# A change to a kernel

A Trainium2 kernel in Tile for eight cores. Each change is traced through the code before it is run; then its result is given, and at the end why.

## The inputs

From the reference program:

~~~python
kernel_name = 'mk_rec_standalone_d1_rec_r8_cb001e'
_drawn_inputs = setup_float32
def setup_float32(seed: int=0):
    np.random.seed(seed)
    _w = jnp.asarray
    def _rec_inputs():
        import jax
        import jax.numpy as jnp
        _rk = jax.random.key(0)
        r_inputs = -0.000849101 + 1.0004 * jax.random.normal(jax.random.fold_in(_rk, 1), (512, 39, 16), jnp.float32)
        return r_inputs
    r_inputs = _rec_inputs()
    def _L0_rec_setup():
        import jax, jax.numpy as jnp
        import numpy as np
        B, F0, D = (256, 39, 16)
        LAYER_SIZES = [128, 128, 128]
        key = jax.random.key(0)
        ks = jax.random.split(key, 1 + 2 * len(LAYER_SIZES))
        inputs = jax.random.normal(ks[0], (B, F0, D), dtype=jnp.float32)
        out = {'inputs': inputs}
        field_nums = [F0]
        for i, size in enumerate(LAYER_SIZES):
            fk = field_nums[-1]
            fan_in = F0 * fk
            scale = np.sqrt(2.0 / (fan_in + size)).astype(np.float32)
            out[f'w{i}'] = jax.random.normal(ks[1 + 2 * i], (F0, fk, size), dtype=jnp.float32) * scale
            out[f'b{i}'] = jnp.zeros((size,), dtype=jnp.float32)
            field_nums.append(size // 2)
        return out
    _L0_rec_all = _L0_rec_setup()
    _L0_rec_in = {k: v for k, v in _L0_rec_all.items() if k in ('w0', 'w1', 'w2', 'b0', 'b1', 'b2')}
    del _L0_rec_all
    return {'r_inputs': r_inputs, 'L0_rec_w0': _L0_rec_in['w0'], 'L0_rec_w1': _L0_rec_in['w1'], 'L0_rec_w2': _L0_rec_in['w2'], 'L0_rec_b0': _L0_rec_in['b0'], 'L0_rec_b1': _L0_rec_in['b1'], 'L0_rec_b2': _L0_rec_in['b2']}
def setup_float32(seed=0):
    import zlib
    import numpy as np
    out = dict(_drawn_inputs(seed))
    spreads = {'L0_rec_b0': (0.0, 0.1), 'L0_rec_b1': (0.0, 0.1), 'L0_rec_b2': (0.0, 0.1)}
    factors = {}
    for name, (base, spread) in spreads.items():
        noise = np.random.default_rng([zlib.crc32(name.encode()), seed]).standard_normal(out[name].shape)
        drawn = base * np.exp(spread * noise) if base else spread * noise
        out[name] = jnp.asarray(drawn.astype(out[name].dtype))
    for name, factor in factors.items():
        out[name] = (out[name] * factor).astype(out[name].dtype)
    return out
def setup_inputs():
    return {k: jnp.asarray(v).astype(jnp.bfloat16) for k, v in setup_float32(0).items()}
~~~

## The kernel

This version passes the check below.

~~~python
from contextlib import ExitStack
import concourse.bass as bass
import ml_dtypes
import numpy as np
from concourse import mybir
BF = mybir.dt.bfloat16
F32 = mybir.dt.float32
ALU = mybir.AluOpType
ACTF = mybir.ActivationFunctionType
AX = mybir.AxisListType
EQ = ALU.is_equal
BLOC = 64
NC = 4
NS = 12
NB = BLOC // NC
N = NB * 16
H = BLOC // 2
FIELDS = [list(range(a, a + 15, 2)) for a in (0, 1, 16, 17)] + [list(range(31, 39))]
XA, XB = 0, 2
def pair4(p, g):
    if p < 112:
        return 32 + p // 16, 2 * (p % 16) + g
    e, i = divmod(p - 112, 7)
    return 32 + i, 32 + (i + 2 * e + g) % 7
def input_shard_spec():
    return {"r_inputs": (("core_a", "core_b", "hbm"), None, None)}
def tables():
    tab, tab2 = np.zeros((39, 7, 128), np.float32), np.zeros((49, 5, 128), np.float32)
    for p in range(128):
        kl, h8 = divmod(p, 8)
        for g in range(2):
            tab[2 * kl + g, XA + g, p] = 1
        for t in range(5):
            tab[FIELDS[t][h8], XB + t, p] = t < 4 or h8 > 0
        for g in range(2 * (p < 126)):
            i, j = pair4(p, g)
            tab2[i, 0, p] = tab2[j, 1 + g, p] = 1
            if j >= 32:
                tab2[7 * (i - 32) + j - 32, 3 + g, p] = tab2[7 * (j - 32) + i - 32, 3 + g, p] = 1
    return [t.reshape(len(t), -1).astype(ml_dtypes.bfloat16) for t in (tab, tab2)]
def kernel(tc, ins, outs):
    nc = tc.nc
    x, out = ins["r_inputs"], outs[0]
    w0, w1, w2 = ins["L0_rec_w0"], ins["L0_rec_w1"], ins["L0_rec_w2"]
    bs = [ins["L0_rec_b0"], ins["L0_rec_b1"], ins["L0_rec_b2"]]
    t1, t2 = tables()
    tab_d = nc.inline_tensor(t1)
    tab2_d = nc.inline_tensor(t2)
    with tc.sbuf_pool(name="c", bufs=1) as cp, tc.sbuf_pool(name="zp", bufs=6) as zp, \
            tc.tile_pool(name="dr", bufs=1, space=bass.MemoryType.DRAM) as dr, \
            tc.tile_pool(name="pz", bufs=3, space=bass.MemoryType.PSUM) as pz, \
            tc.tile_pool(name="pb", bufs=4, space=bass.MemoryType.PSUM) as pb, \
            tc.tile_pool(name="ps", bufs=1, space=bass.MemoryType.PSUM) as ps, \
            tc.manual_schedule():
        xA = cp.tile([128, NB, 16], BF, name="xA")
        xB = cp.tile([128, NB, 16], BF, name="xB")
        tab = cp.tile([128, 7 * 128], BF, name="tab")
        tab2 = cp.tile([128, 5 * 128], BF, name="tab2")
        spr = cp.tile([128, 4, 16, 8], BF, name="spr")
        xs = dr.tile([42, H * 16], BF, name="xs")
        w0s = cp.tile([128, 5, 2, 128], BF, name="w0s")
        wT = cp.tile([128, 2, 128], BF, name="wT")
        w4p = [cp.tile([128, 2, 128], BF, name=f"w4p{i}") for i in range(2)]
        w0c = cp.tile([128, 3, 128], BF, name="w0c")
        w4 = cp.tile([128, 2, 128], BF, name="w4")
        bb = cp.tile([128, 3], BF, name="bb")
        bias = cp.tile([128, 3], F32, name="bias")
        wl = [cp.tile([128, 5, 4, 128], BF, name=f"wl{i}") for i in range(2)]
        xb = cp.tile([128, 2, 5, 2 * N], BF, name="xb")
        xa = cp.tile([128, 2, 2, 2 * N], BF, name="xa")
        y4 = cp.tile([128, 2, 2 * N], BF, name="y4")
        a4 = cp.tile([128, 2, 2, 2 * N], BF, name="a4")
        r = [cp.tile([128, BLOC, 16], BF, name=f"r{i}") for i in range(3)]
        xk = [cp.tile([128, 2, 4, 2 * N], BF, name=f"xk{i}") for i in range(2)]
        S = [cp.tile([128, 192], BF, name=f"S{i}") for i in range(3)]
        one = cp.tile([128, 1], BF, name="one")
        ident = cp.tile([128, 128], BF, name="ident")
        idm = cp.tile([128, 16, 8], BF, name="idm")
        mask = cp.tile([128, 1], F32, name="mask")
        pre = cp.tile([1, 1], BF, name="pre")
        idmf = idm[:].rearrange("p k h -> p (k h)")
        def cols(c):
            return slice(c * N, (c + 1) * N)
        def at(tile, s, c):
            return tile[:, c // 2, s, (c % 2) * N:(c % 2 + 1) * N]
        def fields(w, t):
            f = FIELDS[t]
            return w[f[0]:f[-1] + 1:f[1] - f[0]]
        def ldw0(eng, t):
            if t in (1, 3):
                eng.dma_start(out=w0s[:, t, 1], in_=fields(w0, t)[:, 1:32:2, :].rearrange("h k s -> k h s"))
            else:
                eng.dma_start(out=w0s[:, t].rearrange("p g s -> p (g s)"),
                              in_=fields(w0, t)[:, 0:32, :].rearrange("h (k g) s -> k h (g s)", g=2))
        def ldwT(eng, i):
            eng.dma_start(out=wT[:, i], in_=w0[1:32:2, 16 * i:16 * i + 15:2, :])
        def ldw(eng, i, t):
            eng.dma_start(out=wl[i][:, t].rearrange("p g s -> p (g s)"),
                          in_=fields((w1, w2)[i], t).rearrange("h (k g) s -> k h (g s)", g=4))
        lo, hi, both = slice(0, N), slice(N, 2 * N), slice(0, 2 * N)
        def zero_fill(eng, t):
            eng.memset(t.bitcast(F32), 0.0)
        def ldbias(eng, i):
            eng.dma_start(out=bb[:, i:i + 1], in_=bs[i][:].rearrange("(s o) -> s o", o=1))
        nc.vector.memset(one[:], 1.0)
        zero_fill(nc.gpsimd, xA[:].rearrange("p b d -> p (b d)"))
        zero_fill(nc.vector, tab[:])
        zero_fill(nc.vector, xB[:].rearrange("p b d -> p (b d)"))
        zero_fill(nc.vector, tab2[:])
        zero_fill(nc.vector, w0c[:].rearrange("p g s -> p (g s)"))
        nc.sync.dma_start(out=xA[0:39], in_=x[0:NB].rearrange("b h d -> h b d"))
        nc.sync.dma_start(out=tab[0:39], in_=tab_d[:, :])
        nc.sync.dma_start(out=tab2[0:49], in_=tab2_d[:, :])
        nc.sync.dma_start(out=xB[0:39], in_=x[NB:H].rearrange("b h d -> h b d"))
        ldw0(nc.sync, 0)
        ldw0(nc.sync, 2)
        nc.sync.dma_start(out=xs[0:39].rearrange("h (b d) -> h b d", d=16), in_=x[H:].rearrange("b h d -> h b d"))
        ldw0(nc.sync, 1)
        ldw0(nc.sync, 3)
        nc.sync.dma_start(out=xs[39:42].rearrange("h (b d) -> h b d", d=16), in_=x[H:, 32:35].rearrange("b h d -> h b d"))
        nc.gpsimd.dma_start(out=w4p[0][0:112].rearrange("p g s -> p (g s)"), in_=w0[32:39, 0:32, :].rearrange("i (m g) s -> i m (g s)", g=2))
        nc.gpsimd.affine_select(out=ident[:], in_=one[:].to_broadcast([128, 128]), pattern=[[-1, 128]], base=0,
                                channel_multiplier=1, compare_op=EQ, fill=0.0)
        for g in range(2):
            nc.gpsimd.dma_start(out=w4p[1][0:112, g], in_=w0[g:32:2, 32:39, :].rearrange("m i s -> i m s"))
        nc.gpsimd.dma_start(out=w0c[0:49, 1], in_=w0[32:39, 32:39, :])
        ldwT(nc.gpsimd, 0)
        ldwT(nc.gpsimd, 1)
        ldbias(nc.gpsimd, 0)
        for t in range(4):
            ldw(nc.gpsimd, 0, t)
        ldbias(nc.gpsimd, 1)
        ldbias(nc.gpsimd, 2)
        zero_fill(nc.vector, y4[96:128, 1])
        zero_fill(nc.vector, a4[96:128, 1].rearrange("p g n -> p (g n)"))
        for t in S:
            zero_fill(nc.vector, t[:])
        nc.scalar.activation(pre[:], one[0:1, :], ACTF.Relu)
        nc.scalar.copy(spr[:], ident[:].rearrange("p (k g) -> p g k", g=4)[:, :, 0:16].unsqueeze(3).to_broadcast([128, 4, 16, 8]))
        nc.vector.tensor_copy(idm[:, :, 1:8], ident[:].rearrange("p (k h) -> p k h", h=8)[:, :, 1:8])
        nc.vector.memset(idm[:, :, 0], 0.0)
        with nc.allow_low_precision("0/1"):
            nc.vector.tensor_reduce(mask[:], idmf, AX.X, ALU.max)
        def busy(n):
            pw = ps.tile([128, 512], F32, name="s")
            for _ in range(n):
                nc.tensor.matmul(pw[:], one[:].to_broadcast([128, 128]), one[:].to_broadcast([128, 512]), start=True, stop=True)
        busy(6)
        def rep(us, q, dst, copy, tab=tab):
            w = q.stop - q.start
            p = pb.tile([128, 512], F32, name="pb")
            for i, u in enumerate(us):
                nc.tensor.matmul(p[:, i * w:(i + 1) * w], tab[:, u:u + 128],
                                 (xB if q.start else xA)[:].rearrange("p b d -> p (b d)"), start=True, stop=True)
            copy(dst, p[:, 0:len(us) * w] if len(us) == 1 else p[:].rearrange("p (u n) -> p u n", u=len(us)))
        act, dve = nc.scalar.copy, nc.vector.tensor_copy
        def rep_xa(c, copy):
            rep((128 * XA, 128 * (XA + 1)), cols(c), at(xa, slice(0, 2), c), copy)
        def rep_xb(c, t, copy):
            rep((128 * (XB + t), 128 * (XB + t + 2)), cols(c), at(xb, slice(t, t + 3, 2), c), copy)
        def rep_x4(c, copy):
            rep((128 * (XB + 4),), cols(c), at(xb, 4, c), copy)
        def rep_y4(c, copy):
            rep((0,), cols(c), y4[:, c // 2, half(c)], copy, tab2)
        def rep_a4(c, copy):
            rep((128, 256), cols(c), at(a4, slice(0, 2), c), copy, tab2)
        def half(c):
            return slice((c % 2) * N, (c % 2 + 1) * N)
        def mult(eng, dst, a, b):
            eng.tensor_tensor(dst, a, b, op=ALU.mult)
        def prod0(p, q, part, eng):
            n = q.stop - q.start
            b, a = xb[:, p, :, q], xa[:, p, :, q]
            zt = zp.tile([128, 2, 2, n] if part == 0 else [128, 2, n], BF, name=f"z{min(part, 1)}_{n}")
            if part == 0:
                mult(eng, zt[:], b[:, 0:3:2].unsqueeze(2).to_broadcast([128, 2, 2, n]), a.unsqueeze(1).to_broadcast([128, 2, 2, n]))
                return [(w0s[:, 2 * i, g], zt[:, i, g]) for i in range(2) for g in range(2)]
            if part == 1:
                mult(eng, zt[:], b[:, 1:4:2], a[:, 1:2].to_broadcast([128, 2, n]))
                return [(w0s[:, 2 * i + 1, 1], zt[:, i]) for i in range(2)]
            mult(eng, zt[:], y4[:, p, q].unsqueeze(1).to_broadcast([128, 2, n]), a4[:, p, :, q])
            return [(w4[:, g], zt[:, g]) for g in range(2)]
        def prod(li, p, q, g0, ng, eng=None):
            n = q.stop - q.start
            t = slice(0, 4) if eng is None else slice(4, 5)
            nt = t.stop - t.start
            zt = zp.tile([128, ng, nt, n], BF, name=f"zt{ng}_{nt}_{n}")
            mult(eng or nc.vector, zt[:], xb[:, p, t, q].unsqueeze(1).to_broadcast([128, ng, nt, n]),
                 xk[li - 1][:, p, g0:g0 + ng, q].unsqueeze(2).to_broadcast([128, ng, nt, n]))
            return [(wl[li - 1][:, t.start + u, g0 + g], zt[:, g, u]) for g in range(ng) for u in range(nt)]
        def mm(z, pairs, first=False, last=False, q=slice(0, None)):
            for i, (w, m) in enumerate(pairs):
                nc.tensor.matmul(z, w, m[:, q], start=first and i == 0, stop=last and i == len(pairs) - 1)
        def relu(z, li, c, n=1):
            nc.scalar.activation(r[li][:, c * NB:(c + n) * NB].rearrange("p b d -> p (b d)"), z[:], ACTF.Relu, bias=bias[:, li:li + 1])
        def spread(li, c, gs=range(4), eng=nc.sync):
            for g in gs:
                eng.dma_start(out=xk[li][:, c // 2, g, half(c)], in_=r[li][g:64:4, c * NB:(c + 1) * NB].rearrange("p b d -> p (b d)").unsqueeze(1).to_broadcast([16, 8, N]))
        def zero():
            return pz.tile([128, N], F32, name="z")
        def dsum(li, c, b0=0):
            lo = 64 if li < 2 else 0
            q = slice(c * NB + b0, c * NB + NB)
            with nc.allow_low_precision("f32 sum of 16, rounded once to the output type"):
                nc.vector.tensor_reduce(S[li][lo:128, q], r[li][lo:128, q], AX.X, ALU.add)
        def asum(li, b):
            lo = 64 if li < 2 else 0
            with nc.allow_low_precision("f32 sum of 16, rounded once to the output type"):
                nc.scalar.activation(r[li][lo:, b], r[li][lo:, b], ACTF.Relu, accum_out=S[li][lo:, b:b + 1])
        def asums(n):
            for _ in range(n):
                asum(*sums.pop(0))
        def drop_spare(i):
            nc.scalar.activation(wl[i][:, 4], wl[i][:, 4], ACTF.Copy, scale=mask[:])
        sums = [(0, b) for b in range(NB, BLOC)] + [(1, b) for b in range(NB, 2 * NB)]
        def spread_pe(c, i, copy):
            p = pb.tile([128, 512], F32, name="pb")
            for g in range(2):
                nc.tensor.matmul(p[:, g * N:(g + 1) * N], spr[:, 2 * i + g].rearrange("p k h -> p (k h)"),
                                 r[0][:, c * NB:(c + 1) * NB].rearrange("p b d -> p (b d)"), start=True, stop=True)
            if i:
                copy(xk[0][:, c // 2, 2 * i:2 * i + 2, half(c)], p[:].rearrange("p (u n) -> p u n", u=2))
            else:
                for g in range(2):
                    copy(xk[0][:, c // 2, g, half(c)], p[:, g * N:(g + 1) * N])
        rep_xb(0, 0, act)
        rep_xa(0, dve)
        rep_xb(0, 1, act)
        rep_y4(0, act)
        rep_a4(0, act)
        a0, a1, a2 = [prod0(0, lo, k, nc.vector) for k in range(3)]
        nc.vector.tensor_tensor(w0s[:, 0:3:2, 1], w0s[:, 0:3:2, 1], wT[:, 0:2], op=ALU.add)
        nc.vector.tensor_copy(bias[:, 0:1], bb[:, 0:1])
        p4 = pb.tile([128, 512], F32, name="pb")
        for i, (u, w) in enumerate(((ident[0:112], w4p[0][0:112]), (ident[0:112], w4p[1][0:112]), (tab2[:, 384:512], w0c[:, 1:3]), (tab2[:, 512:640], w0c[:, 0:2]))):
            nc.tensor.matmul(p4[:, 0:256], u, w.rearrange("p g s -> p (g s)"), start=i == 0, stop=i == 3)
        act(w4[:].rearrange("p g s -> p (g s)"), p4[:, 0:256])
        rep_xb(1, 0, act)
        z0 = zero()
        mm(z0[:], a0[0::2], first=True)
        rep_xa(1, act)
        rep_x4(0, dve)
        mm(z0[:], a2)
        mm(z0[:], a1)
        mm(z0[:], a0[1::2], last=True)
        relu(z0, 0, 0)
        rep_xb(1, 1, act)
        b0 = prod0(0, hi, 0, nc.vector)
        rep_y4(1, dve)
        b1 = prod0(0, hi, 1, nc.vector)
        z1 = zero()
        spread_pe(0, 0, act)
        rep_a4(1, act)
        mm(z1[:], b0, first=True)
        spread_pe(0, 1, act)
        rep_x4(1, act)
        nc.sync.dma_start(out=xa[:, 1].rearrange("p g n -> p (g n)"), in_=xs[0:32].rearrange("(k g) n -> k (g n)", g=2).unsqueeze(1).to_broadcast([16, 8, 4 * N]))
        for a in range(2):
            nc.sync.dma_start(out=xb[:, 1, 2 * a:2 * a + 2].rearrange("p g n -> p (g n)"), in_=xs[16 * a:16 * a + 16].rearrange("(h q) n -> h (q n)", q=2).unsqueeze(0).to_broadcast([16, 8, 4 * N]))
        v = xs[32:42]
        nc.sync.dma_start(out=y4[0:112, 1], in_=xs[32:39].unsqueeze(1).to_broadcast([7, 16, 2 * N]))
        nc.sync.dma_start(out=a4[0:112, 1].rearrange("p g n -> p (g n)"), in_=xs[0:32].rearrange("(m g) n -> m (g n)", g=2).unsqueeze(0).to_broadcast([7, 16, 4 * N]))
        nc.sync.dma_start(out=y4[112:126, 1], in_=xs[32:39].unsqueeze(0).to_broadcast([2, 7, 2 * N]))
        nc.sync.dma_start(out=a4[112:126, 1].rearrange("p g n -> p (g n)"), in_=bass.AP(v.tensor, v.offset, [[4 * N, 2], [2 * N, 7], [1, 4 * N]]))
        ldw(nc.sync, 0, 4)
        mm(z1[:], b1)
        e = [prod(1, 0, lo, 0, 1)]
        b2 = prod0(0, hi, 2, nc.vector)
        e += [prod(1, 0, lo, g, 1) for g in (1, 2)]
        zA = zero()
        mm(zA[:], e[0][:3], first=True)
        mm(z1[:], b2, last=True)
        mm(zA[:], e[0][3:])
        relu(z1, 0, 1)
        spread(0, 1)
        nc.sync.dma_start(out=xb[:, 1, 4], in_=xs[31:39].unsqueeze(0).to_broadcast([16, 8, 2 * N]))
        mm(zA[:], e[1])
        mm(zA[:], e[2])
        e4 = prod(1, 0, lo, 0, 2, nc.gpsimd) + prod(1, 0, lo, 2, 2, nc.gpsimd)
        asums(10)
        for c, q in ((2, lo), (3, hi)):
            k = [prod0(1, q, 0, nc.vector), prod0(1, q, 1, nc.gpsimd)]
            if c == 2:
                e = prod(1, 0, lo, 3, 1)
            k.append(prod0(1, q, 2, nc.vector))
            if c == 3:
                nc.vector.tensor_copy(bias[:, 1:3], bb[:, 1:3])
                ldw(nc.gpsimd, 1, 2)
                spread(0, 2, [3], nc.gpsimd)
            z = zero()
            for w in k:
                mm(z[:], w, first=w is k[0], last=w is k[2])
            relu(z, 0, c)
            if c == 2:
                mm(zA[:], e)
            spread(0, c, range(3 if c == 2 else 4))
            asums(6 if c == 2 else 3)
        mm(zA[:], e4, last=True)
        relu(zA, 1, 0)
        spread(1, 0, (0, 1))
        ldw(nc.sync, 1, 0)
        spread(1, 0, (2, 3))
        ldw(nc.sync, 1, 1)
        asums(9)
        sizes = (64, 32, 16, 16)
        mine = [cp.tile([k, 128], BF, name=f"mine{i}") for i, k in enumerate(sizes)]
        every = [cp.tile([k, 8, 128], BF, name=f"every{i}") for i, k in enumerate(sizes)]
        orow = out[:, :].rearrange("(r b) s -> b r s", r=8)
        stack = ExitStack()
        re = cp.tile([128, NB, 16], BF, name="re")
        Se = cp.tile([128, 16], BF, name="Se")
        def send(cc, i, tp, b0, n, c0):
            act(mine[i][:], tp[0:n, 0:128])
            sem = cc.sems[i]
            inc = cc.remote_dma_broadcast_einops(every[i][:], mine[i][:], remote_sem=sem, repeat="R p f -> S p R f")
            cc.wait_inc(sem, inc, acquire=[every[i][:]])
            nc.sync.dma_start(out=orow[b0:b0 + n, :, c0:c0 + 128], in_=every[i][:])
        def flip(li, b0, n, tp, c0):
            lo = 64 if li < 2 else 0
            nc.tensor.matmul(tp[:, c0:c0 + 128 - lo], S[li][:, b0:b0 + 128], ident[:, lo:128], start=True, stop=True)
        seq = [(1, 1), (1, 2), (1, 3), (2, 0), (2, 1), (2, 2), (2, 3)]
        dsums = [[], [(1, 0)], [], [(1, 2)], [(1, 3)], [(2, 0), (2, 1)], [(2, 2)]]
        for n, (li, c) in enumerate(seq):
            z = zero()
            late = n == 1
            if n < 6:
                w = []
                for g in (0, 2) if n < 3 else (0,):
                    w += prod(li, c // 2, half(c), g, 2 if n < 3 else 4, nc.gpsimd)
                if n < 2:
                    ldw(nc.gpsimd, 1, 3 + n)
            if n == 3:
                dsum(0, 0)
            e = [prod(li, c // 2, half(c), g, 1 if late else 2) for g in (range(4) if late else (0, 2))]
            for k in dsums[n]:
                dsum(*k)
            if n == 6:
                break
            if n == 3:
                e[0] = [e[0][i] for i in (0, 2, 3, 4, 6, 7, 1, 5)]
            mm(z[:], e[0], first=True)
            if n == 5:
                tp = ps.tile([128, 512], F32, name="s")
                flip(0, 0, 64, tp, 0)
                flip(1, 0, 64, tp, 64)
                cc = stack.enter_context(tc.collective(replica_groups=[list(range(8))], shared_outs=[e[:] for e in every], sems=4))
                send(cc, 0, tp, 0, 64, 0)
                w6 = prod(2, 1, hi, 0, 2, nc.gpsimd)
                mm(z[:], e[1][:6])
                e[1] = e[1][6:]
                tp = ps.tile([128, 512], F32, name="s")
                flip(2, 0, 32, tp, 0)
                send(cc, 1, tp, 0, 32, 128)
                w6 += prod(2, 1, hi, 2, 2, nc.gpsimd)
            for p in e[1:]:
                mm(z[:], p)
            mm(z[:], w, last=True)
            relu(z, li, c)
            if li == 1:
                spread(1, c)
            if n in (0, 2):
                drop_spare(n // 2)
            asums((8, 12, 10, 6, 0, 0, 0)[n])
        def last_sum(z, b):
            nc.vector.tensor_scalar(re[:, b].rearrange("p b d -> p (b d)"), z, bias[:, 2:3], 0.0, op0=ALU.add, op1=ALU.max)
            with nc.allow_low_precision("f32 sum of 16, rounded once to the output type"):
                nc.vector.tensor_reduce(Se[:, b], re[:, b], AX.X, ALU.add)
        for b in (slice(0, NS), slice(NS, NB)):
            q = slice(16 * b.start, 16 * b.stop)
            z = zero()
            mm(z[:, q], e[0], first=True, q=q)
            mm(z[:, q], w6[:2], q=q)
            mm(z[:, q], e[1], q=q)
            if b.start == 0:
                tp = ps.tile([128, 512], F32, name="s")
                flip(2, 32, 16, tp, 0)
                send(cc, 2, tp, 32, 16, 128)
            mm(z[:, q], w6[2:], last=True, q=q)
            last_sum(z[:, q], b)
        tp = ps.tile([128, 512], F32, name="s")
        nc.tensor.matmul(tp[0:16, 0:128], Se[:], ident[:], start=True, stop=True)
        send(cc, 3, tp, 48, 16, 128)
        stack.close()
~~~

## The check

Each version is built for the chip and then run in the instruction-level simulator with its race detector on. The run must end, and the outputs must be finite and agree with the reference within bounds. A version can fail by a data race, a semaphore race, a deadlock, NaN or inf, wrong values, a read of memory that it has not written, or a refusal by the build. The simulator fills memory that was never written with NaN and refuses most reads of bytes that still belong to an earlier tile. Tile gives a tile its slot at its first write; tiles of one tag take their slots in the order in which the code first writes them, while other ready work may be reordered; a deadlock over slots is found when the kernel is built. The race detector takes semaphore waits and drains, with what follows from them, as order. Queue order serves between TensorE's matmuls and transposes, except in the row-tile case below; on another engine it does not order a compute instruction's write after an earlier compute instruction's read, whatever the distance. It also counts as data races, when nothing orders them, two engines on one PSUM bank and 32-partition quadrant, reads included; two matmuls from different row tiles of one tiling mode into one bank and quadrant; and two Pool instructions in which different Q7 cores both read or both write the same 16 partitions, the cores being counted from each operand's start partition. A wait on an engine's compute instruction covers its earlier compute instructions. Most reads of SBUF or PSUM bytes last written under another tensor's name are refused, padding included.

## Change 1, to the kernel above

~~~diff
--- before.py
+++ after.py
@@ -61,6 +61,8 @@
         w0s = cp.tile([128, 5, 2, 128], BF, name="w0s")
         wT = cp.tile([128, 2, 128], BF, name="wT")
         w4p = [cp.tile([128, 2, 128], BF, name=f"w4p{i}") for i in range(2)]
+        wF = cp.tile([128, 2, 128], BF, name="wF")
+        wM = cp.tile([128, 3, 128], BF, name="wM")
         w0c = cp.tile([128, 3, 128], BF, name="w0c")
         w4 = cp.tile([128, 2, 128], BF, name="w4")
         bb = cp.tile([128, 3], BF, name="bb")
@@ -130,11 +132,13 @@
         for t in range(4):
             ldw(nc.gpsimd, 0, t)
         ldbias(nc.gpsimd, 1)
-        ldbias(nc.gpsimd, 2)
+        nc.gpsimd.dma_start(out=wF[0:64, 0], in_=w0[0:16:2, 16:31:2, :])
+        nc.gpsimd.dma_start(out=wF[64:128, 1], in_=w0[17:32:2, 1:16:2, :])
         zero_fill(nc.vector, y4[96:128, 1])
         zero_fill(nc.vector, a4[96:128, 1].rearrange("p g n -> p (g n)"))
         for t in S:
             zero_fill(nc.vector, t[:])
+        zero_fill(nc.vector, wF[:].rearrange("p g s -> p (g s)"))
         nc.scalar.activation(pre[:], one[0:1, :], ACTF.Relu)
         nc.scalar.copy(spr[:], ident[:].rearrange("p (k g) -> p g k", g=4)[:, :, 0:16].unsqueeze(3).to_broadcast([128, 4, 16, 8]))
         nc.vector.tensor_copy(idm[:, :, 1:8], ident[:].rearrange("p (k h) -> p k h", h=8)[:, :, 1:8])
@@ -175,6 +179,16 @@
             if part == 0:
                 mult(eng, zt[:], b[:, 0:3:2].unsqueeze(2).to_broadcast([128, 2, 2, n]), a.unsqueeze(1).to_broadcast([128, 2, 2, n]))
                 return [(w0s[:, 2 * i, g], zt[:, i, g]) for i in range(2) for g in range(2)]
+            if part == 3:
+                mult(eng, zt[:], b[:, 2:3].to_broadcast([128, 2, n]), a)
+                return [(wM[:, 1], zt[:, 0]), (w0s[:, 2, 1], zt[:, 1])]
+            if part == 4:
+                mult(eng, zt[:], b[:, 0:2], a[:, 1:2].to_broadcast([128, 2, n]))
+                return [(w0s[:, 0, 1], zt[:, 0]), (wM[:, 2], zt[:, 1])]
+            if part == 5:
+                for u, t, g in ((slice(0, 64), 0, 0), (slice(64, 128), 3, 1)):
+                    mult(eng, zt[u, 0], b[u, t], a[u, g])
+                return [(wM[:, 0], zt[:, 0])]
             if part == 1:
                 mult(eng, zt[:], b[:, 1:4:2], a[:, 1:2].to_broadcast([128, 2, n]))
                 return [(w0s[:, 2 * i + 1, 1], zt[:, i]) for i in range(2)]
@@ -271,6 +285,13 @@
         mm(zA[:], e[0][:3], first=True)
         mm(z1[:], b2, last=True)
         mm(zA[:], e[0][3:])
+        pM = pb.tile([128, 512], F32, name="pb")
+        for i, ops in enumerate((((w0s[0:64, 0, 0], ident[0:64]), (w0s[64:128, 3, 1], ident[64:128])),
+                                 ((w0s[:, 2, 0], ident[:]), (wF[:, 0], ident[:])),
+                                 ((w0s[:, 1, 1], ident[:]), (wF[:, 1], ident[:])))):
+            for j, (w, u) in enumerate(ops):
+                nc.tensor.matmul(pM[:, i * 128:(i + 1) * 128], u, w, start=j == 0, stop=j == 1)
+        act(wM[:].rearrange("p g s -> p (g s)"), pM[:, 0:384])
         relu(z1, 0, 1)
         spread(0, 1)
         nc.sync.dma_start(out=xb[:, 1, 4], in_=xs[31:39].unsqueeze(0).to_broadcast([16, 8, 2 * N]))
@@ -279,17 +300,18 @@
         e4 = prod(1, 0, lo, 0, 2, nc.gpsimd) + prod(1, 0, lo, 2, 2, nc.gpsimd)
         asums(10)
         for c, q in ((2, lo), (3, hi)):
-            k = [prod0(1, q, 0, nc.vector), prod0(1, q, 1, nc.gpsimd)]
+            k = [prod0(1, q, 3, nc.vector), prod0(1, q, 4, nc.gpsimd), prod0(1, q, 5, nc.vector)]
             if c == 2:
                 e = prod(1, 0, lo, 3, 1)
             k.append(prod0(1, q, 2, nc.vector))
             if c == 3:
-                nc.vector.tensor_copy(bias[:, 1:3], bb[:, 1:3])
+                nc.vector.tensor_copy(bias[:, 1:2], bb[:, 1:2])
                 ldw(nc.gpsimd, 1, 2)
                 spread(0, 2, [3], nc.gpsimd)
             z = zero()
+            k = [k[i] for i in ((0, 2, 1, 3) if c == 2 else (0, 2, 3, 1))]
             for w in k:
-                mm(z[:], w, first=w is k[0], last=w is k[2])
+                mm(z[:], w, first=w is k[0], last=w is k[3])
             relu(z, 0, c)
             if c == 2:
                 mm(zA[:], e)
@@ -301,6 +323,7 @@
         ldw(nc.sync, 1, 0)
         spread(1, 0, (2, 3))
         ldw(nc.sync, 1, 1)
+        ldbias(nc.sync, 2)
         asums(9)
         sizes = (64, 32, 16, 16)
         mine = [cp.tile([k, 128], BF, name=f"mine{i}") for i, k in enumerate(sizes)]
@@ -331,6 +354,7 @@
                     ldw(nc.gpsimd, 1, 3 + n)
             if n == 3:
                 dsum(0, 0)
+                nc.vector.tensor_copy(bias[:, 2:3], bb[:, 2:3])
             e = [prod(li, c // 2, half(c), g, 1 if late else 2) for g in (range(4) if late else (0, 2))]
             for k in dsums[n]:
                 dsum(*k)
~~~

### Trace

1. The diff, hunk by hunk.
 - New SBUF tiles wF [128,2,128] and wM [128,3,128], BF, pool "c", bufs=1.
 - `ldbias(nc.gpsimd, 2)` leaves the Pool queue. Two Pool DMAs write `wF[0:64, 0]` and `wF[64:128, 1]`.
 - `zero_fill(nc.vector, wF[...])` is added after the S fills.
 - `prod0` gains parts 3, 4 and 5, tag z1_256 in pool zp.
 - A pM tile, tag "pb" in PSUM, takes six matmuls, and an `act` copies columns 0:384 to wM.
 - The loop over c=2,3 uses parts 3, 4, 5, 2, with a new order of `k` and `last=w is k[3]`; the bias copy narrows to column 1.
 - `ldbias(nc.sync, 2)` comes after the w2 loads on sync.
 - At n == 3 the copy to `bias[:, 2:3]` is added.

2. New space. wF takes 2·128·2 = 512 bytes per partition and wM 768. The growth is small. pM is one bank, and tag "pb" already has four slots. Its first writes follow `rep_x4(1, act)`, and earlier pb tiles are all evacuated by copies already written, so no slot cycle appears.

3. wF's writers, in code order. The code writes `nc.gpsimd.dma_start(out=wF[0:64, 0], in_=w0[0:16:2, 16:31:2, :])`, then the second DMA into `wF[64:128, 1]`, and only after them, past the y4, a4 and S fills, `zero_fill(nc.vector, wF[:]...)`. Does the fill come before or after the data? Tile derives write-after-write order from the order of the code, so the memset waits for both DMAs and then clears all 512 bytes on all 128 partitions. For comparison, xA is filled before `nc.sync.dma_start(out=xA[0:39], ...)`, and y4 is filled before its DMA much later. After the fill nothing writes wF again. Its readers, `(wF[:, 0], ident[:])` and `(wF[:, 1], ident[:])`, read zeros.

4. Do those zeros matter? For p = 8k+h, `w0s[:, 2, 0]` holds w0[16+2h, 2k]. Part 3 multiplies fields 16+2h by 2k with weight wM[:,1], meant to be w0[16+2h,2k] plus, for k<8, the mirror w0[2k,16+2h]. The old part 0 covered the mirror through t=0, g=0 on partitions 64 to 127. Part 5 now takes t=0, g=0 on partitions 0:64 only. So the 64 mirrors come from wF[0:64,0] alone. The same holds for wF[64:128,1]: w0[17+2i,1+2h] replaces the t=3, g=1 weights on partitions 0 to 63, which part 5 leaves out. With zeros, 128 of the 1521 pair weights vanish for chunks 2 and 3. That is about 8 percent of the variance of z, finite and wrong.

5. pM, first pair. `((w0s[0:64, 0, 0], ident[0:64]), (w0s[64:128, 3, 1], ident[64:128]))` with `nc.tensor.matmul(pM[:, i * 128:(i + 1) * 128], u, w, start=j == 0, stop=j == 1)`. For i=0, j=0: stationary `ident[0:64]` is [64,128], moving [64,128], output pM[:,0:128], contraction on partitions 0 to 63. For j=1: contraction on partitions 64 to 127, the same output. K=64 in both, so the array's row tile starts at 0 in one and at 64 in the other, in the same tiling mode. Both write all four quadrants of one bank, at the same columns.

6. Does anything order those two? The Trainium skill's TensorE page says that matmuls placed at different row groups run concurrently in the array. Its PSUM page says different row tiles may not access one bank at the same time, that software must synchronise them, and that such writes raise the collision error. Tile gives two TensorE instructions queue order only, and makes no exception for row tiles. Could the second carry a wait that covers the first? Its operands are w0s[64:128,3,1], loaded by sync, and ident from Pool; neither producer depends on the first matmul. No TensorE instruction or drain lies between them. The pair stays unordered.

7. Other pairs in pM. i=1 and i=2 use `ident[:]` with K=128 over full tiles, one row tile, and queue order serves. `start=True` at i=1 clears the bank's written bits, but i=0's group is finished by then, and data stays. The existing p4 uses ident[0:112], K=112, which exceeds 64 rows and starts at 0, so it is no second row tile. The other matmuls contract 128 rows. Only the i=0 pair splits the rows.

8. w0s beneath pM: `w0s[:, 2, 0]` was not touched by the wT addition, which goes to `w0s[:, 0:3:2, 1]`. `w0s[:,1,1]` and `w0s[:,3,1]` are loaded by `ldw0`; `w0s[64:128,3,1]` is inside that load. wM is written whole by the copy before part 3's matmuls read it.

9. Part 5: `mult(eng, zt[u, 0], b[u, t], a[u, g])` runs for 0:64 and 64:128, each with both inputs starting in the same quadrant, 0 or 2. Together they write all of zt[:,0], the only half returned. Legal and fully written.

10. zp slots: z1_256 gets four tiles per c against six slots. Trip c=3 needs slots held by c=2 tiles, whose matmuls are already written before it and need nothing from c=3. No cycle. The permuted `k` has four elements, k[0] the first and k[3] the last, so the start and stop flags stay whole.

11. Bias column 2: bb column 2 arrives on sync, and the copy at n=3 sits before `relu(z, 2, 0)` of the same trip; `last_sum` comes later. The copy into column 1 precedes `relu(zA, 1, 0)`. Closed by those lines.

12. Ranking. The row-tile pair of step 5 is present on every schedule as adjacent unsynchronised writes, met while the kernel runs, under the detector's own clause. The zeroed wF would spoil values, but it shows only when outputs are compared. The forecast is a reported PSUM race, with wrong values behind it.

Verdict before the run: it fails with a data race (chance of passing: 2 in 100).

### Result

The version failed with a data race.

~~~text
concourse.bass_interp.WorkerRaceCondition: Worker process crashed during simulation: 1 (exit code 1), 2 (exit code 1), 3 (exit code 1), 4 (exit code 1), 5 (exit code 1), 6 (exit code 1), 7 (exit code 1), 8 (exit code 1)
Worker 1 raised bass_rust.PsumBankConflict: PSUM bank conflict (core 0): PE WRITE(pb_310) and the earlier PE WRITE(pb_310) both use PSUM bank 3, partitions 0-31, and nothing orders them: the earlier instruction is PE instruction #110 and engine PE is only synchronized with PE instructions through #78. PSUM collision: two Tensor Engine matmuls from different row tiles (stationary operands at SBUF partitions 0 and 64, tiling mode 64x128) write the same PSUM bank quadrant (partitions 0-127 and 0-127) without ordering. The PE array runs different row tiles of one tiling mode concurrently; on trn2  [cut]
Prior Instruction I-311 :  PE Matmult out=[dt.float32@pb_310_set:[[512, 128], [1, 128]]] in=[dt.bfloat16@w0s_121_set:[[1280, 64], [1, 128]], dt.bfloat16@ident_146_set:[[128, 64], [1, 128]]] start_tensor_calc=True stop_tensor_calc=False tile_size=(64, 128) tile_position=(0, 0) ldweights=False  layer=timed_kernel
Current Instruction I-312 :  PE Matmult out=[dt.float32@pb_310_set:[[512, 128], [1, 128]]] in=[dt.bfloat16@w0s_121_set+82816:[[1280, 64], [1, 128]], dt.bfloat16@ident_146_set+8192:[[128, 64], [1, 128]]] start_tensor_calc=False stop_tensor_calc=True tile_size=(64, 128) tile_position=(64, 0) ldweights=False  layer=timed_kernel
Prior Instruction Traceback:
File "kernel.py", line 293, in kernel
nc.tensor.matmul(pM[:, i * 128:(i + 1) * 128], u, w, start=j == 0, stop=j == 1)
Current Instruction Traceback:
File "kernel.py", line 293, in t
~~~

## Trying a fix

Steps 5 and 6 found this: I-311 and I-312 are the pair at `i` 0, tile positions (0, 0) and (64, 0), both in bank 3. Plain copies can fill `wM[:, 0]` without row tiles. Step 3's late `wF` fill is mended too, by moving it before the loads.

~~~diff
--- before.py
+++ after.py
@@ -111,4 +111,5 @@
         zero_fill(nc.vector, tab2[:])
         zero_fill(nc.vector, w0c[:].rearrange("p g s -> p (g s)"))
+        zero_fill(nc.vector, wF[:].rearrange("p g s -> p (g s)"))
         nc.sync.dma_start(out=xA[0:39], in_=x[0:NB].rearrange("b h d -> h b d"))
         nc.sync.dma_start(out=tab[0:39], in_=tab_d[:, :])
@@ -139,5 +140,4 @@
         for t in S:
             zero_fill(nc.vector, t[:])
-        zero_fill(nc.vector, wF[:].rearrange("p g s -> p (g s)"))
         nc.scalar.activation(pre[:], one[0:1, :], ACTF.Relu)
         nc.scalar.copy(spr[:], ident[:].rearrange("p (k g) -> p g k", g=4)[:, :, 0:16].unsqueeze(3).to_broadcast([128, 4, 16, 8]))
@@ -287,10 +287,11 @@
         mm(zA[:], e[0][3:])
         pM = pb.tile([128, 512], F32, name="pb")
-        for i, ops in enumerate((((w0s[0:64, 0, 0], ident[0:64]), (w0s[64:128, 3, 1], ident[64:128])),
-                                 ((w0s[:, 2, 0], ident[:]), (wF[:, 0], ident[:])),
+        for i, ops in enumerate((((w0s[:, 2, 0], ident[:]), (wF[:, 0], ident[:])),
                                  ((w0s[:, 1, 1], ident[:]), (wF[:, 1], ident[:])))):
             for j, (w, u) in enumerate(ops):
                 nc.tensor.matmul(pM[:, i * 128:(i + 1) * 128], u, w, start=j == 0, stop=j == 1)
-        act(wM[:].rearrange("p g s -> p (g s)"), pM[:, 0:384])
+        act(wM[0:64, 0], w0s[0:64, 0, 0])
+        act(wM[64:128, 0], w0s[64:128, 3, 1])
+        act(wM[:, 1:3].rearrange("p g s -> p (g s)"), pM[:, 0:256])
         relu(z1, 0, 1)
         spread(0, 1)
~~~

The four matmuls left in `pM` all contract 128 rows, so queue order serves. The two copies keep each half on its own partitions, and with the `pM` copy they write all three planes of `wM`. The early fill leaves the mirrored weights in `wF`, restoring 128 pair weights. No tile is added. The main risk is another ordering or value fault, hidden so far, in the new parts of `prod0` or the late bias load; their recount shows none. Chance of passing: 88 in 100.

The patched version passed the check.

The run confirms that the version with both mends passes; it was not run on a chip. The patch cures the fault, since no matmul into `pM` now contracts half the partitions. It gives up TensorE's part in `wM[:, 0]` for two ScalarE copies; VectorE copies were not tried. All of the change's products and merged weights remain. No run tested the moved `wF` fill alone, so that hunk is not proven by itself.

## Why change 1 failed

The deciding rule is in the check above and on the Trainium skill's PSUM page: different row tiles of one tiling mode may not write one bank and quadrant without ordering. Before the change every matmul contracted from partition 0, so queue order served. A chip would be harmed: the skill measured error 1004 at four or more fp32 columns per matmul for such writes, and here there are 128. This kernel on a chip: not run.

The trace in hindsight. The forecast was right, and steps 5 and 6 decided it. Step 7's conclusion holds, with one detail to add: two of p4's four matmuls contract 112 rows from partition 0, and its `tab2`/`w0c` two contract 128. Step 4's count, 64 + 64 = 128 of 39·39 = 1521, is right. The wF fault of step 3 was masked by the earlier stop, so its wrong values were never seen in a run; the patched version does not have it, since the fill now stands before the DMAs.

To carry over. When matmuls contract over parts of the partitions, check whether any two on different row tiles of one tiling mode write the same PSUM bank and quadrant with nothing but queue order between them, because queue order does not cover different row tiles.
